# A change to a kernel

A Trainium2 kernel in raw Bass. Each change is traced through the code before it is run; then its result is given, and at the end why.

## The inputs

From the reference program:

~~~python
kernel_name = 'mk_metaformer_d2_conv_nhwc256_r2_1051cb'
~~~

The reference program's inputs, by name, type and shape:

~~~text
x: float32 [4, 112, 112, 128]
L0_conv_w_qkv: float32 [128, 384]
L0_conv_q_bias: float32 [128]
L0_conv_v_bias: float32 [128]
L0_conv_scale: float32 [8, 1, 1]
L0_conv_cpb_w1: float32 [2, 256]
L0_conv_cpb_b1: float32 [256]
L0_conv_cpb_w2: float32 [256, 8]
L0_conv_w_proj: float32 [128, 128]
L0_conv_b_proj: float32 [128]
L0_ffn_attention_mask: float32 [8, 1, 1, 2048]
L0_ffn_wr: float32 [128, 1]
L0_ffn_br: float32 [1]
L0_ffn_w1: float32 [128, 512]
L0_ffn_b1: float32 [512]
L0_ffn_w2: float32 [512, 128]
L0_ffn_b2: float32 [128]
L1_conv_w: float32 [3, 3, 128, 128]
L1_ffn_W_gat: float32 [128, 16]
L1_ffn_att_src: float32 [4, 4]
L1_ffn_att_dst: float32 [4, 4]
L1_ffn_b_gat: float32 [16]
L1_ffn_ln_gamma: float32 [16]
L1_ffn_ln_beta: float32 [16]
L1_ffn_W1: float32 [4, 128, 256]
L1_ffn_b1: float32 [4, 256]
L1_ffn_W2: float32 [4, 256, 128]
L1_ffn_b2: float32 [4, 128]
L1_ffn_edge_index: int32 [2, 524288]
~~~

## The kernel

This version passes the check below. Parts that the changes do not touch are left out, as marked.

~~~python
from contextlib import ExitStack
import numpy as np
import concourse.bass as bass
from concourse import mybir
F32 = mybir.dt.float32
BF16 = mybir.dt.bfloat16
I32 = mybir.dt.int32
ALU = mybir.AluOpType
ACT = mybir.ActivationFunctionType
AX_X = mybir.AxisListType.X
P = 128
B, H, W, C = 4, 112, 112, 128
M = B * H * W
E = 524288
EP = E // P
NPP = M // P
BLK = 64
# ... lines 18 to 31 left out
WIN, SHIFT, HEADS, HD = 8, 4, 8, 16
PAIRS = M // P
PPS = 7
STRIPS = PAIRS // PPS
SPI = H // WIN
GRP = 4
VW = 2 * HD + 2
QK_EPS = 1.55e-05
TINY = 1e-30
class Bias:
    T, HID = (2 * WIN - 1) ** 2, 256
    def __init__(self, nc, ctx, d, tables):
        def sb(name, shape, dt=F32):
            return ctx.enter_context(nc.sbuf_tensor("mb_" + name, shape, dt))
        T, HID = self.T, self.HID
# ... lines 47 to 50 left out
        self.bias, self.masks = sb("bias", [P, HEADS, WIN * WIN]), sb("masks", [P, 4, WIN * WIN])
# ... lines 52 to 54 left out
    def sync(self, sp):
        d, sem, T, bt_dram, bias_dram = self.d, self.sem, self.T, self.tables["bt"], self.tables["bias"]
# ... lines 57 to 63 left out
        with sp.Fori(0, WIN) as qr:
            with sp.Fori(0, WIN) as qc:
                at = (7 - qr) * 15 + (7 - qc)
                src = bass.AP(bt_dram.tensor, at, [[T, HEADS], [15, WIN], [1, WIN]])
                dst = bass.AP(bias_dram.tensor, (qr * WIN + qc) * 512, [[64, HEADS], [8, WIN], [1, WIN]])
                sp.dma_start(dst, src).then_inc(sem["spread"], 16)
        sp.wait_ge(sem["spread"], 16 * WIN * WIN)
        for w in range(2):
            sp.dma_start(self.bias[64 * w:64 * w + 64, :, :].rearrange("p h k -> p (h k)"), bias_dram).then_inc(sem["bias_in"], 16)
# ... lines 73 to 76 left out
    def tensor(self, pe, banks):
# ... lines 78 to 82 left out
        for m in range(2):
            last = nc.tensor.matmul(banks[2][0:HEADS, 0:T], self.w2[:, m, :], self.hid[:, m, :], start=m == 0, stop=m == 1)
        last.then_inc(sem["table"], 1)
    def scalar(self, act, banks):
        nc, sem, T = self.nc, self.sem, self.T
        for m in range(2):
            act.wait_ge(sem["hidden"], m + 1)
            nc.scalar.activation(self.hid[:, m, :], banks[m][:, 0:T], ACT.Relu, bias=self.b1[:, m:m + 1]).then_inc(sem["relu"], 1)
        act.wait_ge(sem["table"], 1)
        nc.scalar.activation(self.bt[:, 0, :], banks[2][0:HEADS, 0:T], ACT.Exp, scale=-1.0).then_inc(sem["exp"], 1)
    def sigmoid(self, v):
# ... lines 94 to 97 left out
        nc.vector.reciprocal(bt[:, 0, :], bt[:, 1, :]).then_inc(sem["sig"], 1)
        v.wait_ge(sem["sig"], 2)
        nc.vector.tensor_scalar(bt[:, 2, :], bt[:, 0, :], 16.0, None, ALU.mult).then_inc(sem["sig"], 1)
    def add_masks(self, v):
# ... lines 102 to 104 left out
        for m in range(4):
            mk = self.masks[:, m, :].rearrange("p (o k) -> p o k", o=1).to_broadcast([P, HEADS, WIN * WIN])
            nc.vector.tensor_tensor(self.full[:, m, :, :], self.bias[:, :, :], mk, ALU.add).then_inc(sem["sum"], 1)
def sort_edges(nc, edges, sgn_dram, ident_dram, src_dram, dst_dram, same_dram, first_dram, bias):
    with ExitStack() as ctx:
        def sb(name, shape, dt):
            return ctx.enter_context(nc.sbuf_tensor(name, shape, dt))
        def sem(name):
            return ctx.enter_context(nc.semaphore(name))
# ... lines 114 to 119 left out
        ident = sb("so_ident", [P, P], F32)
        banks = [ctx.enter_context(nc.psum_tensor(f"so_ps{i}", [P, 512], F32)) for i in range(8)]
# ... lines 122 to 127 left out
        NCH, LOCAL = 8, 12
# ... lines 129 to 144 left out
        with nc.Block() as block:
# ... lines 146 to 156 left out
            def _(sp):
# ... lines 158 to 160 left out
                sp.dma_start(ident[:, :], ident_dram).then_inc(loaded, 16)
                bias.sync(sp)
# ... lines 163 to 168 left out
            def _(act):
                bias.scalar(act, banks)
                act.wait_ge(loaded, 64)
                for item, (s, m, t, f) in zip(plan, at):
                    if item[0] == "flip":
                        _, a, b, k = item
                        act.wait_ge(stepped.sem, s)
                        for c in range(NCH):
                            w = slice(512 * c, 512 * c + 512)
                            nc.scalar.activation(b[:, w], a[:, w], ACT.Copy,
                                                 scale=sgn[:, k - LOCAL:k - LOCAL + 1]).then_inc(scaled.sem, 1)
                    elif item[0] == "turn":
                        _, a, b = item
                        for c in range(0, NCH, 2):
                            act.wait_ge(turned.sem, t + c + 1)
                            nc.scalar.activation(b[:, 512 * c:512 * c + 512], banks[c][:, :], ACT.Copy).then_inc(moved.sem, 1)
            @block.tensor
            def _(pe):
                bias.tensor(pe, banks)
                pe.wait_ge(loaded, 64)
                for item, (s, m, t, f) in zip(plan, at):
# ... lines 190 to 195 left out
                    for c in range(NCH):
                        if f and t // NCH % 2 == 0:
                            pe.wait_ge(scaled.sem, f - NCH + c + 1)
                        for q in range(4):
                            w = slice(512 * c + P * q, 512 * c + P * (q + 1))
                            last = nc.tensor.transpose(banks[c][:, P * q:P * (q + 1)], a[:, w], ident[:, :])
                        last.then_inc(turned.sem, 1)
            @block.vector
            def _(v):
# ... lines 205 to 220 left out
                for n, (item, (s, m, t, f)) in enumerate(zip(plan, at)):
                    if n == 8:
                        bias.sigmoid(v)
                    if n == 50:
                        bias.add_masks(v)
                    if item[0] == "stage":
# ... lines 227 to 232 left out
                        r = slice(None, None, -1) if mirror and d > 1 else slice(None)
# ... lines 234 to 256 left out
        clear(nc, (loaded, stepped.sem, scaled.sem, turned.sem, moved.sem, stored, *bias.sem.values()))
# ... lines 258 to 266 left out
def attention(nc, d, tables, x1_dram, score_sb, stats_sb, search):
    with ExitStack() as ctx:
        def sb(name, shape, dt=F32):
            return ctx.enter_context(nc.sbuf_tensor("at_" + name, shape, dt))
        def ps(name, shape):
            return ctx.enter_context(nc.psum_tensor("at_" + name, shape, F32))
        def sem(name):
            return ctx.enter_context(nc.semaphore("at_" + name))
        ident = sb("ident", [P, P])
        wqkv = sb("wqkv", [P, 3 * C])
        wproj = sb("wproj", [P, C])
# ... lines 278 to 283 left out
        eps = sb("eps", [P, 3])
# ... lines 285 to 290 left out
        x1 = [sb(f"x1{i}", [P, PPS, C]) for i in range(2)]
# ... lines 292 to 297 left out
        wln = [sb(f"wln{i}", [P, PPS]) for i in range(2)]
        wrs = [sb(f"wrs{i}", [P, PPS]) for i in range(2)]
        wdot = [sb(f"wdot{i}", [P, PPS]) for i in range(2)]
        wtmp = [sb(f"wtmp{i}", [P, 2, PPS]) for i in range(2)]
        junk = [sb(f"junk{i}", [P, C]) for i in range(2)]
        xh = [sb(f"xh{i}", [P, C]) for i in range(2)]
        xT = [sb(f"xT{i}", [P, 2, P]) for i in range(2)]
        xT2 = [t[:, :, :].rearrange("p k c -> p (k c)") for t in xT]
        qk = [sb(f"qk{i}", [P, 2 * P]) for i in range(2)]
        sq = [sb(f"sq{i}", [P, 2 * P]) for i in range(2)]
        nl = [sb(f"nl{i}", [P, 2 * P]) for i in range(2)]
# ... lines 309 to 335 stand in the diff
            for u in range(-4, HALF):
                emit(Step(eng, u, u, 0, 0, True, False))
            with eng.Fori(1, STRIPS // 2 - 1) as i:
                for u in range(HALF):
                    emit(Step(eng, u, i * HALF + u, i * 2, i, False, False))
            for u in range(HALF + 3):
                emit(Step(eng, u, N - HALF + u, STRIPS - 2, STRIPS // 2 - 1, False, True))
        class Step:
            def __init__(self, eng, u, t, s0, i, first, last):
                self.eng, self.u, self.t, self.s0, self.i, self.first, self.last = eng, u, t, s0, i, first, last
            def has(self, off):
                return not (self.first and self.u + off < 0) and not (self.last and self.u + off >= HALF)
            def wait(self, name, off, per=1, k=None):
                if self.has(off):
                    self.eng.wait_ge(S[name], (self.t + off) * per + (per if k is None else k))
            def slot(self, off):
                return (self.u + off) % 2
            def strip(self, off):
                s = (self.u + off) // PPS
                return self.s0 + s, s % 2, (self.u + off) % PPS
        with nc.Block() as block:
            @block.sync
            def _(sp):
                for dst, src in ((ident[:, :], d["ident"]), (wqkv[:, :], d["w_qkv"]), (wproj[:, :], d["w_proj"]),
# ... lines 360 to 365 left out
                def emit(p):
                    strip, s, j = p.strip(4)
                    if p.has(4) and j == PPS - 1 and not p.last and p.u + 4 < HALF:
                        p.wait("xh", 4)
                        sp.sem_inc(S["passed_sp"], 1)
# ... lines 371 to 373 left out
                    if p.has(-3) and j == PPS - 1:
                        p.wait("x1", -3)
                        sp.dma_start(x1_dram[bass.ds(strip, 1)].rearrange("o p u c -> (o p) u c"), x1[s][:, :, :]).then_inc(S[f"x_out{s}"], 16)
                pairs_of(sp, emit)
                for s in range(2):
                    sp.wait_ge(S[f"x_out{s}"], 16 * (STRIPS // 2))
            @block.tensor
            def _(pe):
                pe.wait_ge(S["consts_in"], 16 * 8)
                pe.wait_ge(S["setup"], 5)
                nc.tensor.matmul(p_proj, vb_cols[:, :], wproj[:, :], start=True, stop=False)
                nc.tensor.matmul(p_proj, ones[0:1, :], bproj[:, :], start=False, stop=True).then_inc(S["beff_p"], 1)
                pe.wait_ge(S["setup"], 6)
                def emit(p):
# ... lines 388 to 393 stand in the diff
                        p.wait("xT", 3)
                        p.wait("v", 2)
                        for j in range(2):
                            nc.tensor.matmul(p_qkv[:, j, :], wqkv[:, C * j:C * (j + 1)], xT2[r][:, 0:P], start=True, stop=True)
# ... lines 398 to 408 stand in the diff
                                rows = slice(32 * g, 32 * g + 32)
# ... lines 410 to 442 stand in the diff
                        p.wait("pT", -1)
                        for g in range(GRP):
                            mm = nc.tensor.transpose(p_pT[:, g, :], pr[p.slot(0)][:, P * g:P * (g + 1)], ident[:, :])
                        mm.then_inc(S["pTp"], 1)
                pairs_of(pe, emit)
            @block.gpsimd
            def _(pool):
                def emit(p):
                    if p.has(3):
                        r = p.slot(3)
                        p.wait("qk", 3)
                        p.wait("norm", 1)
                        nc.gpsimd.tensor_tensor(sq[r][:, :], qk[r][:, :], qk[r][:, :], ALU.mult).then_inc(S["sq"], 1)
                    at, j = (p.i, p.u // PPS), p.u % PPS
                    if 0 <= p.u < HALF and j < 3:
                        search.gather_firsts(pool, at, ((0, 1, 2), (3, 4), (5, 6))[j])
                    if 0 <= p.u < HALF and j > 3:
                        search.gather_blocks(pool, at, ((0, 1, 2), (3, 4), (5, 6))[j - 4])
                pairs_of(pool, emit)
            @block.scalar
            def _(act):
                nc.scalar.preload_act_table_set("natural_log_exp_and_others")
                act.wait_ge(S["consts_in"], 16 * 8)
                nc.scalar.activation(kscale[:, 0:1], consts[:, 1:2], ACT.Exp).then_inc(S["ks"], 1)
                act.wait_ge(S["setup"], 5)
                def xrstd(s, strip):
                    act.wait_ge(S["xstat"], 2 * (strip + 1))
                    nc.scalar.activation(lnv[s][:, :], mv[s][:, :, 1], ACT.Ln, bias=eps[:, 0:1]).then_inc(S["xrstd"], 1)
                    act.wait_ge(S["xrstd"], 2 * strip + 1)
                    nc.scalar.activation(rstd[s][:, :], lnv[s][:, :], ACT.Exp, scale=-0.5).then_inc(S["xrstd"], 1)
                def wrstd(s, strip):
                    act.wait_ge(S["wstat"], strip + 1)
                    nc.scalar.activation(wln[s][:, :], wmv[s][:, :, 1], ACT.Ln, bias=eps[:, 1:2]).then_inc(S["wrstd"], 1)
                    act.wait_ge(S["wrstd"], 2 * strip + 1)
                    nc.scalar.activation(wrs[s][:, :], wln[s][:, :], ACT.Exp, scale=-0.5).then_inc(S["wrstd"], 1)
                def emit(p):
                    if p.u == 0 or p.u == -4:
# ... lines 480 to 485 stand in the diff
                        p.wait("qkvp", 3)
                        p.wait("qkn", 1)
                        p.wait("sq", 1)
                        p.wait("outp", -4)
                        nc.scalar.activation(qk[r][:, 0:P], p_qkv[:, 0, :], ACT.Identity, bias=consts[:, 0:1])
                        nc.scalar.activation(qk[r][:, P:2 * P], p_qkv[:, 1, :], ACT.Copy).then_inc(S["qk"], 1)
# ... lines 492 to 513 stand in the diff
                        twice = p_xT.rearrange("p (o c) -> p o c", o=1).to_broadcast([P, 2, P])
                        nc.scalar.activation(xT[p.slot(4)][:, :, :], twice, ACT.Copy).then_inc(S["xT"], 1)
                    if p.has(0):
                        p.wait("pTp", 0)
                        p.wait("outp", -2)
                        nc.scalar.activation(pT[p.slot(0)][:, :, :], p_pT[:, :, :], ACT.Copy).then_inc(S["pT"], 1)
                    if p.has(2):
                        r = p.slot(2)
                        p.wait("qkn", 2)
                        p.wait("scores", 0)
                        for e in range(2):
                            ins = nc.scalar.activation(kn[r][:, :, e, :], qkn[r][:, P:2 * P].rearrange("p (w k) -> p w k", w=2),
                                                       ACT.Copy, scale=kscale[:, 1 + e:2 + e])
# ... lines 527 to 530 left out
                        xrstd(1 - s, strip + 1)
                    for off in (-4, -3) if p.last and p.u == HALF + 2 else (-4,):
                        strip, s, j = p.strip(off)
                        if j == PPS - 1 and p.has(off):
                            wrstd(s, strip)
                pairs_of(act, emit)
            @block.vector
            def _(v):
                nc.vector.memset(eps[:, 0:1], 1e-6)
                nc.vector.memset(eps[:, 1:2], 1e-5)
                nc.vector.memset(eps[:, 2:3], TINY)
# ... lines 542 to 552 stand in the diff
                v.wait_ge(S["setup"], 3)
                v.wait_ge(S["ks"], 1)
                nc.vector.tensor_scalar(nswr[:, 1:2], nswr[:, 0:1], -1.0, None, ALU.mult)
                for e in range(2):
                    nc.vector.tensor_scalar(kscale[:, 1 + e:2 + e], kscale[:, 0:1], consts[:, 2 + e:3 + e], None, ALU.mult).then_inc(S["setup"], 1)
                v.wait_ge(S["beff_p"], 1)
                nc.vector.tensor_copy(beff[:, :], p_proj).then_inc(S["setup"], 1)
                v.wait_ge(S["setup"], 6)
                def stats(s, strip):
                    v.wait_ge(S[f"x_in{s}"], (strip // 2 + 1) * 16 if isinstance(strip, int) else (strip >> 1) * 16 + 16)
                    for j in range(PPS):
                        ins = nc.vector.bn_stats(st[s][:, j, :], xs[s][:, j, :])
                    ins.then_inc(S["xstat"], 1)
                    v.wait_ge(S["xstat"], 2 * strip + 1)
                    v.sem_inc(S["passed"], 1)
                    for j in range(PPS):
                        ins = nc.vector.bn_aggr(mv[s][:, j, :], st[s][:, j, :])
                    ins.then_inc(S["xstat"], 1)
                def residual(s):
                    be = beff[:, :].rearrange("p (o c) -> p o c", o=1).to_broadcast([P, PPS, C])
                    nc.vector.tensor_tensor(xb[s][:, :, :], xs[s][:, :, :], be, ALU.add).then_inc(S["xb"], 1)
                def score(s, strip):
                    v.wait_ge(S["wrstd"], 2 * (strip + 1))
                    nc.vector.scalar_tensor_tensor(wtmp[s][:, 0, :], wmv[s][:, :, 0], nswr[:, 1:2], wdot[s][:, :],
                                                   ALU.mult, ALU.add).then_inc(S["score"], 1)
                    v.wait_ge(S["score"], 3 * strip + 1)
                    nc.vector.tensor_tensor(wtmp[s][:, 1, :], wtmp[s][:, 0, :], wrs[s][:, :], ALU.mult).then_inc(S["score"], 1)
                    v.wait_ge(S["score"], 3 * strip + 2)
                    nc.vector.tensor_copy(stats_sb[:, bass.ds(strip * PPS, PPS), 0], wmv[s][:, :, 0])
                    nc.vector.tensor_copy(stats_sb[:, bass.ds(strip * PPS, PPS), 1], wrs[s][:, :])
                    nc.vector.tensor_scalar(score_sb[:, bass.ds(strip * PPS, PPS)], wtmp[s][:, 1, :], consts[:, 4:5], None,
                                            ALU.add).then_inc(S["score"], 1)
                def emit(p):
                    if p.u == -4 and p.first:
                        stats(0, 0)
                        residual(0)
                    if p.has(0):
# ... lines 590 to 592 left out
                        p.wait("prob", -2)
                        bias = bm[:, bass.ds(last_row(v, strip) * 2 + int(j == PPS - 1), 1), :].rearrange("p o (g k) -> p (o g) k", g=GRP)
                        nc.vector.tensor_tensor(lg[q][:, :, :].rearrange("p (g e) k -> p g (e k)", g=GRP),
                                                p_s[:, :, 0:P], bias, ALU.add).then_inc(S["logit"], 1)
                    if p.has(0):
                        p.wait("logit", 0, 3, 1)
                        nc.vector.tensor_reduce(mx[q][:, :], lg[q][:, :, :], AX_X, ALU.max).then_inc(S["logit"], 1)
                        p.wait("logit", 0, 3, 2)
                        top = mx[q][:, :].rearrange("p (h o) -> p h o", o=1).to_broadcast([P, HEADS, 64])
                        nc.vector.tensor_tensor(lm[q][:, :, :], lg[q][:, :, :], top, ALU.subtract).then_inc(S["logit"], 1)
                    if p.has(4):
                        strip, s, j = p.strip(4)
                        if j == 0 or p.u == -4:
                            v.wait_ge(S["xrstd"], 2 * (strip + 1))
# ... lines 607 to 621 stand in the diff
                        p.wait("qk", 2)
# ... lines 623 to 628 stand in the diff
                        if j == 0 and not (p.first and p.u - 3 < HALF):
                            v.wait_ge(S[f"x_out{s}"], (p.s0 >> 1) * 16)
                        nc.vector.tensor_tensor(x1[s][:, j, :], p_proj, xb[s][:, j, :], ALU.add).then_inc(S["x1"], 1)
                        p.wait("x1", -3)
                        nc.vector.tensor_tensor_reduce(out=junk[p.slot(-3)][:, :], in0=x1[s][:, j, :], in1=wr[:, :], scale=1.0, scalar=0.0,
                                                       op0=ALU.mult, op1=ALU.add, accum_out=wdot[s][:, j:j + 1])
                        nc.vector.bn_stats(wst[s][:, j, :], x1[s][:, j, :]).then_inc(S["dot"], 1)
                        if j == PPS - 1:
                            p.wait("dot", -3)
                            v.sem_inc(S["passed"], 1)
                            for j in range(PPS):
                                ins = nc.vector.bn_aggr(wmv[s][:, j, :], wst[s][:, j, :])
# ... lines 641 to 661 stand in the diff
        clear(nc, [*S.values(), *search.own.values()])
TPI = H * W
KSEL = TPI // 2 - 1
CPI = TPI // P
MAGIC = 1.5 * 2 ** 23
PADW = W + 2
X2_OUT = 2 * PPS * 16
def select_tokens(nc, d, score_sb, gate_sb, spans):
    with ExitStack() as ctx:
        def sb(name, shape, dt=F32):
            return ctx.enter_context(nc.sbuf_tensor("se_" + name, shape, dt))
# ... lines 673 to 763 left out
    def has(self, off):
        return not isinstance(self.t, int) or 0 <= self.t + off < self.count
    def wait(self, name, off, per=1, k=None):
        if self.has(off):
            self.eng.wait_ge(self.sems[name], (self.t + off) * per + (per if k is None else k))
# ... lines 769 to 775 left out
    def slot(self, off):
        return (self.u + off) % 2
# ... lines 778 to 785 left out
def image_rows(nc, strip, half, rows):
# ... lines 787 to 792 left out
    return nc.s_assert_within(row, 0, B * PADW - rows, skip_runtime_bounds_check_because="strip < STRIPS")
# ... lines 794 to 801 left out
def routed_ffn(nc, d, x1_dram, x2_dram, stats_sb, gate_sb, pixels):
    HID = 4 * C
    with ExitStack() as ctx:
        def sb(name, shape, dt=F32):
            return ctx.enter_context(nc.sbuf_tensor("ff_" + name, shape, dt))
        def two(name, shape, dt=F32):
            return [sb(f"{name}{i}", shape, dt) for i in range(2)]
        def ps(name, shape, dt=F32):
            return ctx.enter_context(nc.psum_tensor("ff_" + name, shape, dt))
        ident = sb("ident", [P, P])
# ... lines 812 to 817 left out
        x1, t1, t12, x2 = (two(n, [P, PPS, C]) for n in ("x1", "t1", "t12", "x2"))
# ... lines 819 to 828 left out
        p_t = [ps(f"p_t{i}", [P, 512]) for i in range(2)]
        p_h = [ps(f"p_h{i}", [P, 512]) for i in range(2)]
        p_y = [ps(f"p_y{i}", [P, 4, P]) for i in range(2)]
        p_q = ps("p_q", [P, 1024], BF16)
        p_o0 = ps("p_o0", [P, 512])
        p_o = [p_o0[:, :], p_h[0][:, 0:3 * P]]
        S = {n: ctx.enter_context(nc.semaphore("ff_" + n)) for n in (
            "consts_in", "ready", "x_in0", "x_in1", "x_out0", "x_out1", "t1", "t12", "trp", "tT", "hp", "hT", "op", "yT", "yp",
            "x2", "stat", "ve", "rstd", "xq", "xi", "qp", "pix", "passed")}
        groups = ((0, 4), (4, 7))
        with nc.Block() as block:
            @block.sync
            def _(sp):
                for dst, src in ((ident[:, :], d["ident"]), (w1[:, :], d["f_w1"]), (w2[:, :, :], d["f_w2"]),
                                 (b1[:, :], d["f_b1"]), (b2[:, :], d["f_b2"].rearrange("o c -> c o"))):
                    sp.dma_start(dst, src).then_inc(S["consts_in"], 16)
                def emit(p):
                    if p.has(2):
                        p.wait("t1", 0)
                        p.wait("t12", 0)
                        sp.dma_start(x1[p.slot(2)][:, :, :], x1_dram[bass.ds(p.t + 2, 1)].rearrange("o p u c -> (o p) u c")).then_inc(S[f"x_in{p.slot(2)}"], 16)
# ... lines 850 to 861 left out
            def _(pe):
                pe.wait_ge(S["consts_in"], 16 * 5)
                pe.wait_ge(S["ready"], 1)
                def emit(p):
                    if p.has(0):
# ... lines 867 to 879 left out
                        for g, (a, b) in enumerate(groups):
                            p.wait("hT", 0, 8, 4 * g + 4)
                            p.wait("yT", -1, 2, g + 1)
                            for m in range(4):
                                mm = nc.tensor.matmul(p_o[g], w2[:, m, :], hT[g][:, m, :], start=m == 0, stop=m == 3)
                            mm.then_inc(S["op"], 1)
                    if p.has(1):
                        for g, (a, b) in enumerate(groups):
                            p.wait("t1", 1)
                            p.wait("tT", 0, 2, g + 1)
                            for j in range(a, b):
                                mm = nc.tensor.transpose(p_t[g][:, P * (j - a):P * (j - a + 1)], t1[p.slot(1)][:, j, :], ident[:, :])
                            mm.then_inc(S["trp"], 1)
                    if p.has(-1):
                        p.wait("xi", -1)
                        p.wait("pix", -2)
                        for j in range(PPS):
                            mm = nc.tensor.transpose(p_q[:, P * j:P * (j + 1)], xi[p.slot(-1)][:, j, :], identb[:, :])
                        mm.then_inc(S["qp"], 1)
                    if p.has(0):
                        for g, (a, b) in enumerate(groups):
                            p.wait("yT", 0, 2, g + 1)
                            p.wait("x2", -1, 2, g + 1)
                            for j in range(a, b):
                                mm = nc.tensor.transpose(p_y[g][:, j - a, :], yT[g][:, P * (j - a):P * (j - a + 1)], ident[:, :])
                            mm.then_inc(S["yp"], 1)
# ... lines 906 to 920 left out
            def _(act):
                act.wait_ge(S["consts_in"], 16 * 5)
                def emit(p):
# ... lines 924 to 940 left out
                    if p.has(-1):
                        p.wait("qp", -1)
                        q = p_q[:, 0:PPS * P].rearrange("p (k r c) -> p r k c", k=14, r=WIN)
                        for hf in range(2):
                            rows = pixels[:, bass.ds(image_rows(nc, p.t - 1, hf, 6) + 1, SHIFT), :]
# ... lines 946 to 1000 left out
                        v.sem_inc(S["passed"], 1)
# ... lines 1002 to 1010 left out
HROWS = ROWS // 2
# ... lines 1012 to 1014 left out
def convolve(nc, d, pixels, x2_dram, x3_dram, tT_dram, rec_dram, recs_dram, start_dram, adst_dram):
    with ExitStack() as ctx:
        def sb(name, shape, dt=F32):
            return ctx.enter_context(nc.sbuf_tensor("co_" + name, shape, dt))
        def two(name, shape, dt=F32):
            return [sb(f"{name}{i}", shape, dt) for i in range(2)]
        def ps(name, shape, dt=F32):
            return ctx.enter_context(nc.psum_tensor("co_" + name, shape, dt))
        ident = sb("ident", [P, P])
# ... lines 1024 to 1030 left out
        eps = sb("eps", [P, 1])
# ... lines 1032 to 1044 left out
        first = sb("first", [W, B * H], I32)
# ... lines 1046 to 1052 left out
        S = {**own, **dict(zip(("sc0", "sc1"), d["soft"][13:15]))}
        with nc.Block() as block:
# ... lines 1055 to 1084 left out
            def _(pe):
                pe.wait_ge(S["consts_in"], 16 * 5)
                pe.wait_ge(S["first"], 1)
                for b in range(B):
                    mm = nc.tensor.transpose(p_f[:, b, :], first_f[:, b, :], ident[0:H, 0:H])
                mm.then_inc(S["firstp"], 1)
                pe.wait_ge(S["wq"], 7)
                def turn(p, h):
                    p.wait("xc", 0, 2, h + 1)
                    p.wait("x3", -1, 2, h + 1)
                    for r in range(HROWS):
                        mm = nc.tensor.transpose(p_x[h][:, r, :], xc[h][:, r, :], ident[:, :])
                    mm.then_inc(S["px"], 1)
                def emit(p):
                    if p.has(0):
                        s = p.slot(0)
                        p.wait("win", 0)
                        for h in range(2):
                            p.wait("xc", -1, 2, h + 1)
                            for k in range(TAPS):
                                dy, dx = k // 3, k % 3
                                mm = nc.tensor.matmul(p_c[h][:, :, :], wq[:, k, :], win[s][:, h, dy:dy + HROWS, dx:dx + W],
# ... lines 1107 to 1109 left out
                    if p.has(-1):
                        s = p.slot(-1)
                        p.wait("t", -1)
                        for h in range(2):
                            p.wait("tT", -2, 2, h + 1)
                            for r in range(HROWS):
                                mm = nc.tensor.transpose(p_t[h][:, r, :], t[s][:, HROWS * h + r, :], ident[0:W, 0:W])
# ... lines 1117 to 1119 left out
                    if p.has(-1):
# ... lines 1121 to 1123 left out
                        for r in range(ROWS):
                            mm = nc.tensor.matmul(p_r[:, r, :], tT[s][:, r, :], wcat[:, :], start=True, stop=True)
# ... lines 1126 to 1135 left out
                        pool.sem_inc(S["passed"], 1)
                        p.wait("rec", -1)
                        pool.sem_inc(S["passed"], 1)
# ... lines 1139 to 1147 left out
            def _(act):
                act.wait_ge(S["consts_in"], 16 * 5)
                nc.scalar.activation(wt[:, :, :], w[:, :, :], ACT.Tanh).then_inc(S["tanh"], 1)
                def emit(p):
                    if p.has(1):
                        s = p.slot(1)
                        p.wait("conv", -1, 2)
                        for h in range(2):
                            rows = bass.ds(image_rows(nc, p.t + 1, h, HROWS + 2), HROWS + 2)
# ... lines 1157 to 1183 left out
            def _(v):
                nc.vector.memset(eps[:, :], 1e-5)
                v.wait_ge(S["consts_in"], 16 * 5)
                nc.vector.tensor_copy(first_f[:, :, :], first_i[:, :, :]).then_inc(S["first"], 1)
                v.wait_ge(S["firstp"], 1)
                nc.vector.tensor_copy(first[:, :], p_f[:, :, :].rearrange("x b y -> x (b y)")).then_inc(S["first"], 1)
# ... lines 1190 to 1212 left out
                def emit(p):
                    if p.has(0):
# ... lines 1215 to 1217 left out
                        for h in range(2):
                            rr = slice(HROWS * h, HROWS * h + HROWS)
# ... lines 1220 to 1226 left out
                        v.sem_inc(S["passed"], 1)
# ... lines 1228 to 1249 left out
class Search:
    def __init__(self, nc, ctx, d, dst_dram, first_dram):
        def sb(name, shape, dt=F32):
            return ctx.enter_context(nc.sbuf_tensor("es_" + name, shape, dt))
# ... lines 1254 to 1265 left out
        self.S = {**self.own, **dict(zip(("first0", "first1", "block0", "block1"), d["soft"][0:4]))}
    def load(self):
        nc, d = self.nc, self.d
        with ExitStack() as ctx:
            ident, diag, ones = (ctx.enter_context(nc.sbuf_tensor("es_" + n, [P, P], F32)) for n in ("ident", "diag", "ones"))
# ... lines 1271 to 1290 left out
    def wait(self, eng, name, at, per, k=None, back=0):
        item = at[0] * 2 + at[1] - back
        if not isinstance(item, int) or item >= 0:
            eng.wait_ge(self.S[name], item * per + (per if k is None else k))
# ... lines 1295 to 1302 left out
        pool.sem_inc(self.S["passed"], 1)
# ... lines 1304 to 1310 left out
        pool.sem_inc(self.S["passed"], 1)
# ... lines 1312 to 1319 left out
    def partition_of(self, v, at):
        s, S, vec = at[1] % 2, self.S, self.nc.vector
        self.wait_gathers(v, "first", at, back=2)
        vec.tensor_copy(self.q[s][:, :], self.ids[:, bass.ds((at[0] * 2 + at[1]) * PPS, PPS)]).then_inc(S["lv0"], 1)
        self.wait(v, "lv0", at, 5, 1)
        self.below(self.q[s], self.heads[:, :].rearrange("p (o n) -> p o n", o=1).to_broadcast([P, PPS, P])).then_inc(S["lv0"], 1)
        self.wait(v, "lv0", at, 5, 2)
        self.count(self.c0[s], P).then_inc(S["lv0"], 1)
        self.wait(v, "lv0", at, 5, 3)
        vec.tensor_scalar(self.r0[s][:, :], self.c0[s][:, :], 1.0, 0.0, ALU.subtract, ALU.max).then_inc(S["lv0"], 1)
        self.wait(v, "lv0", at, 5, 4)
        vec.tensor_copy(self.i0[s][:, :], self.r0[s][:, :]).then_inc(S["lv0"], 1)
    def block_of(self, v, at):
        s, S, vec = at[1] % 2, self.S, self.nc.vector
        self.wait_gathers(v, "first", at)
        self.wait_gathers(v, "block", at, back=2)
        self.below(self.q[s], self.got0[s][:, :, :]).then_inc(S["lv1"], 1)
        self.wait(v, "lv1", at, 5, 1)
        self.count(self.c1[s], BLK).then_inc(S["lv1"], 1)
        self.wait(v, "lv1", at, 5, 2)
        vec.tensor_scalar(self.c1[s][:, :], self.c1[s][:, :], 1.0, 0.0, ALU.subtract, ALU.max).then_inc(S["lv1"], 1)
        self.wait(v, "lv1", at, 5, 3)
        vec.scalar_tensor_tensor(self.r1[s][:, :], self.r0[s][:, :], float(EP // BLK), self.c1[s][:, :], ALU.mult, ALU.add).then_inc(S["lv1"], 1)
        self.wait(v, "lv1", at, 5, 4)
        vec.tensor_copy(self.i1[s][:, :], self.r1[s][:, :]).then_inc(S["lv1"], 1)
    def edge_of(self, v, at):
        s, S, vec = at[1] % 2, self.S, self.nc.vector
        self.wait_gathers(v, "block", at)
        self.below(self.q[s], self.got1[s][:, :, :]).then_inc(S["lv2"], 1)
        self.wait(v, "lv2", at, 4, 1)
        self.count(self.c2[s], BLK).then_inc(S["lv2"], 1)
        self.wait(v, "lv2", at, 4, 2)
        vec.scalar_tensor_tensor(self.c0[s][:, :], self.r1[s][:, :], float(BLK), self.c2[s][:, :], ALU.mult, ALU.add).then_inc(S["lv2"], 1)
        self.wait(v, "lv2", at, 4, 3)
        vec.tensor_copy(self.rp[:, bass.ds((at[0] * 2 + at[1]) * PPS, PPS)], self.c0[s][:, :]).then_inc(S["lv2"], 1)
class Spans:
    def __init__(self, nc, ctx, rp_sb, rp_dram, rps_dram, start_dram, end_dram, adst_dram, carry_dram):
        def sb(name, shape, dt=F32):
            return ctx.enter_context(nc.sbuf_tensor("sp_" + name, shape, dt))
# ... lines 1359 to 1365 left out
        self.saved, self.copied, self.loaded, step, self.stored = self.sems = [
            ctx.enter_context(nc.semaphore("sp_" + n)) for n in ("saved", "copied", "loaded", "step", "stored")]
# ... lines 1368 to 1412 left out
EXPERTS = 4
# ... lines 1414 to 1429 left out
    def wait(self, eng, sem, per, k, back=0):
        if isinstance(self.seq, int):
            if (self.seq - back) * per + k > 0:
                eng.wait_ge(sem, (self.seq - back) * per + k)
        else:
            eng.wait_ge(sem, (self.seq - back) * per + k)
# ... lines 1436 to 1444 left out
def graph_and_experts(nc, d, src_dram, dst_dram, same_dram, first_dram, rec_dram, adst_dram, tT_dram, scan_dram, carry_dram, y_dram):
    with ExitStack() as ctx:
        def sb(name, shape, dt=F32):
            return ctx.enter_context(nc.sbuf_tensor("gr_" + name, shape, dt))
        def two(name, shape, dt=F32):
            return [sb(f"{name}{i}", shape, dt) for i in range(2)]
        def ps(name, shape, dt=F32):
            return ctx.enter_context(nc.psum_tensor("gr_" + name, shape, dt))
        ident = sb("ident", [P, P])
# ... lines 1454 to 1473 left out
        heads, tails, prior, after = (sb(n, [P, CH]) for n in ("heads", "tails", "before", "after"))
# ... lines 1475 to 1490 left out
        S = {**own, **dict(zip(("ga0", "ga1", "gb0", "gb1", "head_in", "carried"), d["soft"][5:11]))}
        with nc.Block() as block:
            @block.sync
            def _(sp):
# ... lines 1495 to 1504 left out
                def store_experts(b):
                    b.wait(sp, S["z"], 1, 1)
                    for q in range(4):
                        rows = bass.AP(y_dram.tensor, b.tokens * (EXPERTS * C) + 32 * q,
# ... lines 1509 to 1544 left out
                        pool.sem_inc(S["passed"], 1)
# ... lines 1546 to 1558 left out
            def _(pe):
                pe.wait_ge(S["consts_in"], 16 * 9)
                def experts(b):
# ... lines 1562 to 1565 left out
                    for x in range(EXPERTS):
                        b.wait(pe, S["yb"], EXPERTS, x + 1, 1)
                        b.wait(pe, S["hT"], 8, 2 * x + 2)
                        for k in range(2):
                            mm = nc.tensor.matmul(p_y[x][:, :], w2[:, 2 * x + k, :], hT[:, 2 * x + k, :], start=k == 0, stop=k == 1)
# ... lines 1571 to 1579 left out
                for k in range(3):
                    mm = nc.tensor.transpose(p_e[:, k, :], ends[:, k, :], ident[:, :])
                mm.then_inc(S["endp"], 1)
                pe.wait_ge(S["end"], 12)
                for k, tile in enumerate((cm, cs)):
                    mm = nc.tensor.transpose(p_c[:, k, :], tile[:, 0:P], ident[0:20, 0:20])
# ... lines 1586 to 1620 left out
            def _(v):
# ... lines 1622 to 1652 left out
                def emit(p):
                    if p.has(-1):
                        s = p.slot(-1)
                        o = 1 - s
                        first = isinstance(p.t, int) and p.t == 1
# ... lines 1658 to 1736 left out
def combine(nc, d, end_dram, scan_dram, carry_dram, recs_dram, x3_dram, y_dram, out_dram):
    with ExitStack() as ctx:
        def sb(name, shape, dt=F32):
            return ctx.enter_context(nc.sbuf_tensor("cb_" + name, shape, dt))
# ... lines 1741 to 1746 left out
        eps = sb("eps", [P, 1])
# ... lines 1748 to 1760 left out
        S = {n: ctx.enter_context(nc.semaphore("cb_" + n)) for n in (
            "consts_in", "set", "in0", "in1", "xy0", "xy1", "pre", "f", "sq", "act", "sum", "prod", "out0", "out1", "passed", "passed_sp")}
# ... lines 1763 to 1777 left out
                        sp.sem_inc(S["passed_sp"], 1)
# ... lines 1779 to 1782 left out
                        sp.sem_inc(S["passed_sp"], 1)
# ... lines 1784 to 1793 left out
                    sp.sem_inc(S["passed_sp"], 1)
# ... lines 1795 to 1809 left out
                        pool.sem_inc(S["passed"], 1)
# ... lines 1811 to 1813 left out
                        pool.sem_inc(S["passed"], 1)
# ... lines 1815 to 1958 left out
def shape_tables():
# ... lines 1960 to 1965 left out
    for row in range(2):
        for col in range(2):
            for w in range(2):
                rr = region if row else np.zeros(WIN, int)
# ... lines 1970 to 1987 left out
def metaformer(nc, d, out_dram):
    def dram(name, shape, dt=F32):
        return nc.dram_tensor(name, shape, dt, kind="Internal").ap()
    src, dst, same, first = dram("src", (E,), I32), dram("dst", (E,)), dram("same", (E,)), dram("first", (P, EP // BLK))
# ... lines 1992 to 1995 left out
    x1, x2, x3 = dram("x1", (STRIPS, P, PPS, C)), dram("x2", (STRIPS, W, WIN, C)), dram("x3", (M, C))
# ... lines 1997 to 2000 left out
    with ExitStack() as ctx:
        score = ctx.enter_context(nc.sbuf_tensor("score", [P, PAIRS], F32))
        gate = ctx.enter_context(nc.sbuf_tensor("gate", [P, PAIRS], F32))
        stats = ctx.enter_context(nc.sbuf_tensor("stats", [P, PAIRS, 2], F32))
        with ExitStack() as inner:
            search = Search(nc, inner, d, dst, first)
# ... lines 2007 to 2009 left out
        pixels = ctx.enter_context(nc.sbuf_tensor("pixels", [P, B * PADW, PADW], BF16))
# ... lines 2011 to 2066 left out
~~~

## The check

Each version is built for the chip and then run in the instruction-level simulator with its race detector on. The run must end, and the outputs must be finite and agree with the reference within bounds. A version can fail by a data race, a semaphore race, a deadlock, NaN or inf, wrong values, a read of memory that it has not written, or a refusal by the build. The simulator fills memory that was never written with NaN and refuses most reads of bytes that still belong to an earlier tile.

## Change 1, to the kernel above

~~~diff
--- before.py
+++ after.py
@@ -309,27 +309,27 @@
         rs = [sb(f"rs{i}", [P, 2 * P]) for i in range(2)]
         qkn = [sb(f"qkn{i}", [P, 2 * P]) for i in range(2)]
         kn = [sb(f"kn{i}", [P, 2, 2, 64]) for i in range(2)]
-        vbd = [sb(f"vbd{i}", [P, 2, GRP, VW]) for i in range(PPS)]
+        vbd = [sb(f"vbd{i}", [P, 2, GRP, 2 * HD]) for i in range(PPS)]
         lg = [sb(f"lg{i}", [P, HEADS, 64]) for i in range(2)]
         lm = [sb(f"lm{i}", [P, HEADS, 64]) for i in range(2)]
         mx = [sb(f"mx{i}", [P, HEADS]) for i in range(2)]
         pr = [sb(f"pr{i}", [P, HEADS * 64]) for i in range(2)]
         pT = [sb(f"pT{i}", [P, GRP, P]) for i in range(2)]
-        rc = [sb(f"rc{i}", [P, HEADS]) for i in range(2)]
-        on = [sb(f"on{i}", [P, C]) for i in range(2)]
-        oT = [sb(f"oT{i}", [P, P]) for i in range(2)]
+        ld = [sb(f"ld{i}", [P, P]) for i in range(2)]
+        rc = [sb(f"rc{i}", [P, P]) for i in range(2)]
+        oT = [sb(f"oT{i}", [P, P]) for i in range(PPS)]
+        heads2 = sb("heads2", [P, 2, HD])
         p_s = ps("p_s", [P, GRP, 512])
         p_proj = p_s[:, 1, P:P + C]
-        p_O = p_s[:, 0, P:P + GRP * VW].rearrange("p (g v) -> p g v", g=GRP)
         p_n = ps("p_n", [P, 512])
+        p_den, p_xT = p_n[:, 256:384], p_n[:, 384:512]
         p_qkv = ps("p_qkv", [P, 4, P])
-        p_tr = ps("p_tr", [P, 512])
-        p_xT, p_oT = p_tr[:, 0:P], p_tr[:, 192:320]
+        p_O = ps("p_O", [P, P])
         p_pT = ps("p_pT", [P, GRP, P])
         S = {n: sem(n) for n in (
             "consts_in", "setup", "ks", "beff_p", "x_in0", "x_in1", "x_out0", "x_out1", "xstat", "xrstd", "xb",
             "xh", "xTp", "xT", "qkvp", "qk", "v", "sq", "norm", "rs", "qkn", "kn", "scores",
-            "logit", "prob", "pTp", "pT", "outp", "on", "oTp", "oT", "proj", "x1", "dot", "wstat", "wrstd", "score", "passed", "passed_sp")}
+            "logit", "prob", "pTp", "pT", "outp", "den", "oT", "proj", "x1", "dot", "wstat", "wrstd", "score", "passed", "passed_sp")}
         N = PAIRS
         HALF = 2 * PPS
         def pairs_of(eng, emit):
@@ -388,6 +388,8 @@
                     if p.has(2):
                         p.wait("sq", 2)
                         p.wait("rs", 1, 2, 1)
+                        p.wait("den", -2, 2, 1)
+                        p.wait("xT", 3)
                         nc.tensor.matmul(p_n[:, 0:256], same_head[:, :], sq[p.slot(2)][:, :], start=True, stop=True).then_inc(S["norm"], 1)
                     if p.has(3):
                         r = p.slot(3)
@@ -398,11 +400,24 @@
                         for j in range(2):
                             mm = nc.tensor.matmul(p_qkv[:, 2 + j, :], xT2[r][:, 64 * j:64 * j + P], wqkv[:, 2 * C:3 * C], start=True, stop=True)
                         mm.then_inc(S["qkvp"], 1)
+                    if p.has(-1):
+                        r = p.slot(-1)
+                        vb = vbd[(p.u - 1) % PPS]
+                        p.wait("pT", -1)
+                        p.wait("v", -1)
+                        p.wait("oT", -2)
+                        p.wait("rs", 2, 2, 1)
+                        for g in range(GRP):
+                            rows = slice(32 * g, 32 * g + 32)
+                            for w in range(2):
+                                nc.tensor.matmul(p_O[rows, 64 * w:64 * w + 64], vb[:, w, g, :], pT[r][:, g, 64 * w:64 * w + 64], start=True, stop=True)
+                        for g in range(GRP):
+                            mm = nc.tensor.matmul(p_den[32 * g:32 * g + 32, :], heads2[:, :, :].rearrange("p e c -> p (e c)"), pT[r][:, g, :], start=True, stop=True)
+                        mm.then_inc(S["outp"], 1)
                     if p.has(1):
                         r = p.slot(1)
                         p.wait("kn", 1)
                         p.wait("logit", 0, 3, 1)
-                        p.wait("on", -2, 2)
                         p.wait("x1", -4)
                         for w in range(2):
                             for g in range(GRP):
@@ -410,33 +425,17 @@
                                 mm = nc.tensor.matmul(p_s[64 * w:64 * w + 64, g, 0:P], qkn[r][rows, 64 * w:64 * w + 64],
                                                       kn[r][rows, w, :, :], start=True, stop=True)
                         mm.then_inc(S["scores"], 1)
-                    if p.has(-1):
-                        r = p.slot(-1)
-                        vb = vbd[(p.u - 1) % PPS]
-                        p.wait("pT", -1)
-                        p.wait("v", -1)
-                        p.wait("logit", 0, 3, 1)
-                        p.wait("on", -2, 2)
-                        for w in range(2):
-                            for g in range(GRP):
-                                mm = nc.tensor.matmul(p_O[64 * w:64 * w + 64, g, :], pT[r][:, g, 64 * w:64 * w + 64],
-                                                      vb[:, w, g, :], start=True, stop=True)
-                        mm.then_inc(S["outp"], 1)
                     if p.has(-3):
                         p.wait("oT", -3)
                         p.wait("logit", 0, 3, 1)
                         p.wait("x1", -4)
-                        nc.tensor.matmul(p_proj, oT[p.slot(-3)][:, :], wproj[:, :], start=True, stop=True).then_inc(S["proj"], 1)
-                    if p.has(-2):
-                        p.wait("on", -2, 2)
-                        p.wait("xT", 3)
-                        p.wait("oT", -3)
-                        nc.tensor.transpose(p_oT, on[p.slot(-2)][:, :], ident[:, :]).then_inc(S["oTp"], 1)
+                        nc.tensor.matmul(p_proj, oT[(p.u - 3) % PPS][:, :], wproj[:, :], start=True, stop=True).then_inc(S["proj"], 1)
                     if p.has(4):
                         r = p.slot(4)
                         p.wait("xh", 4)
                         p.wait("xT", 3)
-                        p.wait("oT", -3)
+                        p.wait("rs", 2, 2, 1)
+                        p.wait("den", -1, 2, 1)
                         nc.tensor.transpose(p_xT, xh[r][:, :], ident[:, :]).then_inc(S["xTp"], 1)
                     if p.has(0):
                         p.wait("prob", 0)
@@ -480,6 +479,13 @@
                         nc.scalar.preload_act_table_set("natural_log_exp_and_others")
                     if p.u == -4 and p.first:
                         xrstd(0, 0)
+                    if p.has(2):
+                        r = p.slot(2)
+                        p.wait("norm", 2)
+                        nc.scalar.activation(nl[r][:, :], p_n[:, 0:256], ACT.Ln, bias=eps[:, 2:3]).then_inc(S["rs"], 1)
+                        p.wait("rs", 2, 2, 1)
+                        p.wait("qkn", 0)
+                        nc.scalar.activation(rs[r][:, :], nl[r][:, :], ACT.Exp, scale=-0.5).then_inc(S["rs"], 1)
                     if p.has(3):
                         r = p.slot(3)
                         vb = vbd[(p.u + 3) % PPS]
@@ -492,22 +498,17 @@
                         pv = p_qkv[:, 2:4, :].rearrange("p w (g k) -> p w g k", g=GRP)
                         nc.scalar.activation(vb[0:64, :, :, 0:16], pv[0:64, :, :, 0:16], ACT.Copy)
                         nc.scalar.activation(vb[64:128, :, :, 16:32], pv[64:128, ::-1, :, 16:32], ACT.Copy).then_inc(S["v"], 1)
-                    if p.has(2):
-                        r = p.slot(2)
-                        p.wait("norm", 2)
-                        nc.scalar.activation(nl[r][:, :], p_n[:, 0:256], ACT.Ln, bias=eps[:, 2:3]).then_inc(S["rs"], 1)
-                        p.wait("rs", 2, 2, 1)
-                        p.wait("qkn", 0)
-                        nc.scalar.activation(rs[r][:, :], nl[r][:, :], ACT.Exp, scale=-0.5).then_inc(S["rs"], 1)
+                    if p.has(-1):
+                        r = p.slot(-1)
+                        p.wait("outp", -1)
+                        nc.scalar.activation(ld[r][:, :], p_den, ACT.Ln).then_inc(S["den"], 1)
+                        p.wait("den", -1, 2, 1)
+                        p.wait("oT", -3)
+                        nc.scalar.activation(rc[r][:, :], ld[r][:, :], ACT.Exp, scale=-1.0).then_inc(S["den"], 1)
                     if p.has(0):
                         p.wait("logit", 0, 3)
                         p.wait("pTp", -2)
                         nc.scalar.activation(pr[p.slot(0)][:, :], lm[p.slot(0)][:, :, :].rearrange("p h k -> p (h k)"), ACT.Exp).then_inc(S["prob"], 1)
-                    if p.has(-2):
-                        p.wait("oTp", -2)
-                        p.wait("xTp", 4)
-                        p.wait("proj", -4)
-                        nc.scalar.activation(oT[p.slot(-2)][:, :], p_oT, ACT.Copy).then_inc(S["oT"], 1)
                     if p.has(4):
                         p.wait("xTp", 4)
                         p.wait("qkvp", 2)
@@ -542,11 +543,11 @@
                 nc.vector.memset(ones[:, :], 1.0)
                 for i in range(PPS):
                     nc.vector.memset(vbd[i][:, :, :, :], 0.0)
+                nc.vector.memset(heads2[:, :, :], 0.0)
                 nc.vector.memset(vb_cols[:, :], 0.0).then_inc(S["setup"], 1)
                 v.wait_ge(S["setup"], 1)
-                for i in range(PPS):
-                    nc.vector.memset(vbd[i][0:64, :, :, 32:33], 1.0)
-                    nc.vector.memset(vbd[i][64:128, :, :, 33:34], 1.0)
+                for e in range(2):
+                    nc.vector.memset(heads2[64 * e:64 * e + 64, e, :], 1.0)
                 v.wait_ge(S["consts_in"], 16 * 8)
                 nc.vector.tensor_scalar(vb_cols[:, :], vb_cols[:, :], consts[:, 5:6], None, ALU.add).then_inc(S["setup"], 1)
                 nc.vector.tensor_reduce(nswr[:, 0:1], wr[:, :], AX_X, ALU.add).then_inc(S["setup"], 1)
@@ -607,15 +608,6 @@
                         p.wait("xTp", 2)
                         nc.vector.tensor_scalar(xh[p.slot(4)][:, :], xs[s][:, j, :], mv[s][:, j, 0:1], rstd[s][:, j:j + 1],
                                                 ALU.subtract, ALU.mult).then_inc(S["xh"], 1)
-                    if p.has(-1):
-                        r = p.slot(-1)
-                        p.wait("outp", -1)
-                        p.wait("oTp", -3)
-                        nc.vector.reciprocal(rc[r][:, :].rearrange("p (g e) -> p g e", g=GRP), p_O[:, :, 32:34]).then_inc(S["on"], 1)
-                        p.wait("on", -1, 2, 1)
-                        rr = rc[r][:, :].rearrange("p (g e o) -> p g e o", g=GRP, o=1).to_broadcast([P, GRP, 2, HD])
-                        nc.vector.tensor_tensor(on[r][:, :].rearrange("p (g e c) -> p g e c", g=GRP, e=2),
-                                                p_O[:, :, 0:32].rearrange("p g (e c) -> p g e c", e=2), rr, ALU.mult).then_inc(S["on"], 1)
                     if p.has(2):
                         r = p.slot(2)
                         p.wait("rs", 2, 2)
@@ -623,6 +615,27 @@
                         p.wait("scores", 0)
                         p.wait("kn", 0)
                         nc.vector.scalar_tensor_tensor(qkn[r][:, :], rs[r][:, :], QK_EPS ** -0.5, qk[r][:, :], ALU.min, ALU.mult).then_inc(S["qkn"], 1)
+                    strip, s, j = p.strip(0)
+                    if j == 1 and p.has(0) and p.has(PPS):
+                        stats(1 - s, strip + 1)
+                    if j == 2 and p.has(0) and p.has(PPS):
+                        residual(1 - s)
+                    if j == 4 and not (p.first and p.u < PPS) and p.u < HALF:
+                        score(1 - s, strip - 1)
+                    if 0 <= p.u < HALF:
+                        k = p.u // PPS
+                        if j == 0 and not (p.first and k == 0):
+                            search.edge_of(v, (p.i, k - 1))
+                        if j == 3:
+                            search.block_of(v, (p.i, k))
+                        if j == 5 and not (p.last and k == 1):
+                            search.partition_of(v, (p.i, k + 1))
+                    if p.has(-1):
+                        r = p.slot(-1)
+                        p.wait("outp", -1)
+                        p.wait("den", -1, 2)
+                        p.wait("proj", -1 - PPS)
+                        nc.vector.tensor_tensor(oT[(p.u - 1) % PPS][:, :], p_O[:, :], rc[r][:, :], ALU.mult).then_inc(S["oT"], 1)
                     if p.has(-3):
                         strip, s, j = p.strip(-3)
                         p.wait("proj", -3)
@@ -641,21 +654,6 @@
                             ins.then_inc(S["wstat"], 1)
                             if p.last and p.u == HALF + 2:
                                 score(s, strip)
-                    strip, s, j = p.strip(0)
-                    if j == 1 and p.has(0) and p.has(PPS):
-                        stats(1 - s, strip + 1)
-                    if j == 2 and p.has(0) and p.has(PPS):
-                        residual(1 - s)
-                    if j == 4 and not (p.first and p.u < PPS) and p.u < HALF:
-                        score(1 - s, strip - 1)
-                    if 0 <= p.u < HALF:
-                        k = p.u // PPS
-                        if j == 0 and not (p.first and k == 0):
-                            search.edge_of(v, (p.i, k - 1))
-                        if j == 3:
-                            search.block_of(v, (p.i, k))
-                        if j == 5 and not (p.last and k == 1):
-                            search.partition_of(v, (p.i, k + 1))
                 search.partition_of(v, (0, 0))
                 pairs_of(v, emit)
                 search.edge_of(v, (STRIPS // 2 - 1, 1))
~~~

### Trace

1. Hunks in order.
 - Buffers: `vbd` loses 2 columns; `rc` becomes [P,P]; `ld`, `heads2` are new; `oT` has 7 slots; `on` goes. `p_O` gets its own tensor; `p_den` and `p_xT` move into `p_n`. Semaphores `on`, `oTp` go, `den` comes.
 - PE norm: waits `den` -2 and `xT` 3 are added.
 - PE: a new `has(-1)` block writes `p_O` and `p_den`; it moves before scores. The `on` wait leaves scores.
 - PE: the old `p_O` block and the `oT` transpose go; proj uses `oT[(p.u - 3) % PPS]`; the `xTp` waits change.
 - ACT: the rstd-of-norm block moves to the front; a new `den` block comes after `v`; the `oT` copy goes.
 - DVE setup: `heads2` memsets replace the ones columns.
 - DVE emit: reciprocal and `on` go; stats, residual, score and search move before `has(-1)` and `has(-3)`; a new `oT` multiply stands between.

2. Is the algebra right? `pT[:, g, :]` has partitions 64e+k and columns 64w+q. `vb[:, w, g, :]` is K=128, M=32, so `p_O[32g:32g+32, 64w:64w+64]` holds channels (e,c) by query. `heads2` has ones at partitions 64e..64e+63, columns 16e..16e+15, so `p_den[32g+16e+c, q]` is that head's denominator. Ln then Exp with scale -1.0 gives its reciprocal. `oT` is already [channel, token], which proj takes as lhsT. Output partitions start at 0/32/64/96, which the Trainium skill allows for column tiles. Values and shapes agree.

3. Is bank `p_n` (512 fp32, one bank if it starts on a bank boundary) free of collisions? PE order at trip u is norm u+2, qkv u+3, `p_O`/`p_den` u-1, scores, proj, xT u+4, pT u. Norm waits for `den` u-2's first increment and `xT` u+3, so the earlier ACT reads are over. `p_den` waits `rs` 2(u+2)+1, after the norm read; the xT read was already waited for. xT u+4 waits for `rs` u+2 and `den` u-1. At the tail, with no norm left, the wait `p.wait("oT", -2)` covers the previous `p_den` read, since DVE waits both `den` counts before `oT`. Closed.

4. `p_O`: PE overwrites after `oT` u-2, which is its only reader. The DVE multiply has one PSUM input and one SBUF input, legal. Whether a 512-byte `p_O` shares a bank with `p_pT` depends on the allocator, which is not printed; nothing rests on it.

5. Slots. `vb` for u+3 is guarded by `outp` -4, 7 pairs back, the same slot. `oT` slot (u-1)%7 was last read by proj u-8, matched by `p.wait("proj", -1 - PPS)`. `rc[r]` waits `oT` u-3, its last reader; `ld` is written and read by ACT with `den` between. HALF=14 is a multiple of 7, so the slots agree across segments. `heads2` is memset to zero, then waited by `setup` 1, then filled; PE waits `setup` 5, incremented later on DVE. Closed.

6. Is there a cycle? At trip u, ACT's first block needs norm u+2 (PE's first) and `qkn` u (DVE trip u-2). PE's `p_O` needs `pT` u-1 (ACT trip u-1), `oT` u-2 (DVE trip u-1), `rs` u+2 (ACT's first). ACT `den` needs `outp` u-1. PE scores need `logit` u, DVE's first block. xTp needs `xh` u+4, produced before DVE reaches `oT`. `prob` u follows `den` on ACT; DVE `oT` then needs only `outp` and `den`. Search at j=3 needs gathers issued by Pool at j=0 to 2, which depend on ACT's `qk` of earlier trips. No cycle on the printed lines.

7. Now the moved block on DVE. `stats(1 - s, strip + 1)` at j=1 writes `st` and `mv` of slot 1-s; `xh` reads slot 1-s only from j=3 of this strip on. `score(1 - s, strip - 1)` at j=4 reads `wmv`, whose aggregation ran at j=2. Both are unharmed.

8. `residual(1 - s)` at j=2: does anything still need `xb[1-s]`? The reader is in `has(-3)`: `nc.vector.tensor_tensor(x1[s][:, j, :], p_proj, xb[s][:, j, :], ALU.add)` with strip(-3). Before the change, `has(-3)` stood ahead of residual; now it stands after.
 - u=2, first segment: residual(1); u-3=-1, so `has(-3)` is false. No harm.
 - u=9: strip 1, s=1, j=2, `p.has(PPS)` true. `residual(0)` rewrites all of `xb[0]` from `xs[0]`, which is strip 2. Then `has(-3)` has u-3=6, strip 0, slot 0, j=6, and reads `xb[0][:, 6, :]`, now strip 2's rows.
 - A middle trip repeats it at u=2 and u=9, where u=2 reads pair -1, the previous strip's j=6.
 - In the last segment u=2 still has `p.has(PPS)`; u=9 does not (16 ≥ 14).
 So the last pair of nearly every strip gets another strip's residual, which would be plainly wrong data.

9. Is that new read ordered after the write? Between them at u=9 stands the `oT` multiply with waits `outp` 8, `den` 8, `proj` 1, then `proj` 6 before the add. PE's proj 6 at trip 9 waits `logit` 9's first increment, which precedes residual on DVE. `outp` 8 and `den` 8 likewise depend on nothing later than DVE work before residual. Residual's own increment is `S["xb"]`, for which DVE shows no wait here. At j=2 neither search nor score runs, so they add no wait.
 The Trainium skill says the DVE drain does not make a same-engine read after write safe: a semaphore wait is needed. The kernel follows that elsewhere, as in `p.wait("x1", -3)` straight after the add. One intervening multiply is a timing accident, not a semaphore order. So the write of `xb[0]` and the read of `xb[0][:, 6, :]` have nothing ordering them.

10. Weighing. Two consequences come from one reorder: an unordered DVE write and read of `xb` at u=9, and wrong `x1` for pair 6 of the strip even if they run in order. The race detector is on and meets the first at that access; the comparison with the reference comes only when the run ends. Both occur on every schedule. The new PSUM sharing and the deadlock questions closed. The forecast is a data race on `xb`, with wrong values as the alternative if the detector took DVE queue order as enough.

Verdict before the run: it fails with a data race (chance of passing: 3 in 100).

### Result

The version failed with a data race.

~~~text
RaceCondition: Single-core race (core 0)
READ(at_xb0) without proper synchronization with prior op WRITE(at_xb0) which is DVE instruction #635, but this READ is only synchronized with DVE instructions through #631.
Prior Instruction I-6652 : DVE TensorTensor out=[dt.float32@at_xb0_set:[[896, 128], [1, 896]]] in=[dt.float32@at_xs0_set:[[896, 128], [1, 896]], dt.float32@at_beff_set:[[128, 128], [0, 7], [1, 128]]] op=AluOpType.add  update:S[at_xb]++1
Current Instruction I-6658 : DVE TensorTensor wait:S[at_proj]>=7 out=[dt.float32@at_x10_set+768:[[896, 128], [1, 128]]] in=[dt.float32@at_p_s_set+640:[[2048, 128], [1, 128]], dt.float32@at_xb0_set+768:[[896, 128], [1, 128]]] op=AluOpType.add  update:S[at_x1]++1
~~~

## Trying a fix

Steps 8 and 9 found this: I-6652 is `residual(0)` at u=9, and I-6658 is the pair 6 add, with `at_proj` at 7 and `at_xb0_set+768` as row 6. DVE synchronization reaches only #631, before write #635. The residual has to follow `has(-3)` again.

~~~diff
--- before.py
+++ after.py
@@ -619,6 +619,4 @@
                     if j == 1 and p.has(0) and p.has(PPS):
                         stats(1 - s, strip + 1)
-                    if j == 2 and p.has(0) and p.has(PPS):
-                        residual(1 - s)
                     if j == 4 and not (p.first and p.u < PPS) and p.u < HALF:
                         score(1 - s, strip - 1)
@@ -655,4 +653,7 @@
                             if p.last and p.u == HALF + 2:
                                 score(s, strip)
+                    strip, s, j = p.strip(0)
+                    if j == 2 and p.has(0) and p.has(PPS):
+                        residual(1 - s)
                 search.partition_of(v, (0, 0))
                 pairs_of(v, emit)
~~~

The old row 6 is now read before `residual` overwrites it, and `p.wait("x1", -3)` orders that read before the write. The next reader comes eight trips later, after many DVE waits. Recomputing `p.strip(0)` undoes the rebinding in `has(-3)`. Stats, score and search keep their new place, since they touch the other slot. The remaining risk is a fault later than u=9, in the middle loop, the tail or the values, which the first stop hid. Chance of passing: 88 in 100.

The patched version passed the check.

The pass confirms that `residual` after the `has(-3)` add closes the race; the patched version was not run on a chip. It cures the fault and gives up only the early place of that one block. The forecast's "since they touch the other slot" is false for stats: `stats(1 - s, strip + 1)` at `j == 1` shares its slot with `has(-3)`, but touches `st` and `mv`, which that block leaves alone. Nor does it fit search, which is safe there because it works on tiles of its own.

## Why change 1 failed

The rule, as the message applies it, is that DVE queue order alone does not order a write and a later read: a wait or an explicit drain has to. In the kernel before the change, `residual` followed `has(-3)`, so `p.wait("x1", -3)` stood between the add's read and the rewrite. On a chip the add would most likely take the wrong strip's rows: the Trainium skill's VectorE page reports that one intervening DVE op removes a stale read.

The trace in hindsight. Steps 8 and 9 decided it. Three steps contain slips. Step 6 says `oT` "needs only `outp` and `den`"; the code also has `p.wait("proj", -1 - PPS)`, pair u-8, which makes no cycle. Step 9 says of the skill "a semaphore wait is needed"; its VectorE page lists the semaphore or one intervening DVE op as each removing the stale read. The checker asks for a wait or an explicit drain.

The second fault named, another strip's residual in pair 6, is absent from the patched version, where the add comes first. Its pass settles the doubts on banks and deadlock for the simulator only. Step 4 left the allocator open, but its "nothing rests on it" goes too far: if `p_O` and `p_pT` shared a bank, PE's transposes for pair u and DVE's read of `p_O` for pair u-1, which no printed wait orders, could collide there on a chip.

To carry over. When a block that refills a double-buffered tile is moved within a software-pipelined loop, find the lagging stage that still reads the slot and check, at the trip where both run, that the last read comes first and that a wait or an explicit drain orders the two.
